# A change to a kernel

A Trainium2 kernel in Tile for eight cores. Each change is traced through the code before it is run; then its result is given, and at the end why.

## The inputs

From the reference program:

~~~python
kernel_name = 'mk_vit_tower_cls_d1_tok_img1024_r4_d35e48'
~~~

The reference program's inputs, by name, type and shape, before any split over the cores:

~~~text
x: bfloat16 [4, 512, 256, 4]
cls_tok: bfloat16 [1, 1, 256]
L0_tok_W0: bfloat16 [512, 256]
L0_tok_W1: bfloat16 [512, 256]
L0_tok_Wo: bfloat16 [256, 512]
L0_attn_Wq1: bfloat16 [256, 256]
L0_attn_Wq2: bfloat16 [256, 256]
L0_attn_Wk1: bfloat16 [256, 256]
L0_attn_Wk2: bfloat16 [256, 256]
L0_attn_Wv: bfloat16 [256, 512]
L0_attn_Wc: bfloat16 [512, 256]
L0_attn_lq1: bfloat16 [16, 16]
L0_attn_lk1: bfloat16 [16, 16]
L0_attn_lq2: bfloat16 [16, 16]
L0_attn_lk2: bfloat16 [16, 16]
L0_ffn_router_w: bfloat16 [64, 256]
L0_ffn_correction_bias: bfloat16 [64]
L0_ffn_up_w: bfloat16 [64, 256, 128]
L0_ffn_down_w: bfloat16 [64, 128, 256]
L0_ffn_shared_up_w: bfloat16 [256, 512]
L0_ffn_shared_down_w: bfloat16 [512, 256]
~~~

## The kernel

This version passes the check below.

~~~python
import contextlib
import math
import ml_dtypes
import numpy as np
import concourse.bass as bass
import concourse.tile as tile
from concourse import mybir
BF = mybir.dt.bfloat16
F32 = mybir.dt.float32
ALU = mybir.AluOpType
ACTF = mybir.ActivationFunctionType
AX = mybir.AxisListType
LAMBDA_INIT = 0.8 - 0.6 * math.exp(-0.3 * (2 - 1))
LN_EPS = 1e-5
NEG = -1.0e30
BIGMASK = 3.0e38
SAFE = 40.0
BSCALE = 33.0
def input_shard_spec():
    return {"x": (("core_a", "core_b"), None, None, None)}
def _consts():
    ident = np.eye(128, dtype=np.float32)
    bdm = np.zeros((128, 8, 32), np.float32)
    aug = np.zeros((128, 128), np.float32)
    for p in range(128):
        if p % 32 <= 16:
            for t in range(8):
                bdm[p, t, 4 * t + p // 32] = 1.0
    aug[0, 16::32] = -BSCALE
    hsel = np.zeros((128, 4), np.float32)
    for p in range(128):
        hsel[p, p // 32] = 1.0
    eye32 = np.zeros((128, 32), np.float32)
    eye32[:32] = np.eye(32)
    st = np.concatenate([ident, aug, bdm.reshape(128, 256), eye32, hsel], axis=1)
    m1 = np.zeros((2, 128, 256), np.float32)
    mm = np.zeros((2, 128, 64), np.float32)
    for par in range(2):
        for r in range(128):
            j, i = divmod(r, 64)
            for c in range(256):
                b, o = divmod(c, 128)
                o, kk = divmod(o, 64)
                ok = b < j or (b == j and kk <= i - (o == 1 and par == 0))
                if not ok:
                    m1[par, r, c] = NEG
        for k in range(128):
            o, kk = divmod(k, 64)
            for i in range(64):
                ok = kk <= i - (o == 1 and par == 0)
                if ok:
                    mm[par, k, i] = BIGMASK
    pt = np.concatenate([mm, m1], axis=2)
    rows = np.zeros((128, 129), np.float32)
    rows[16::32, 0] = 1.0
    for p in range(128):
        rows[p, 1 + 32 * (p // 32) : 33 + 32 * (p // 32)] = 1.0 / 32
    return st, pt, rows
def kernel(tc, ins, outs):
    nc = tc.nc
    PE, ACT, DVE, POOL, SP = nc.tensor, nc.scalar, nc.vector, nc.gpsimd, nc.sync
    out = outs[0]
    mm = PE.matmul
    class Pinned:
        def __init__(self, eng):
            self.eng = eng
        def __getattr__(self, name):
            f = getattr(self.eng, name)
            return lambda *a, **k: tc.keep_in_program_order(f(*a, **k))
    DVP = Pinned(DVE)
    nc.scalar.preload_act_table_set("natural_log_exp_and_others")
    st_np, pt_np, rows_np = _consts()
    st_dram = nc.inline_tensor(st_np.astype(ml_dtypes.bfloat16), name="st_const")
    pt_dram = nc.inline_tensor(pt_np.astype(ml_dtypes.bfloat16), name="pt_const")
    rows_dram = nc.inline_tensor(rows_np, name="rows_const")
    par = nc.partition_id() % 2
    with contextlib.ExitStack() as es:
        wp = es.enter_context(tc.sbuf_pool(name="wp", bufs=1))
        ps = es.enter_context(tc.psum_pool(name="ps", bufs=1))
        dr = es.enter_context(tc.tile_pool(name="dr", bufs=1, space=bass.MemoryType.DRAM))
        def PS(dtype=F32):
            return ps.tile([128, 2, 512 if dtype == F32 else 1024], dtype, tag="s", bufs=2, name="pss")
        def P1(shape, dtype=F32, tag="p", name="psx"):
            return ps.tile(shape, dtype, tag=tag, bufs=2 if tag == "p" else 1, name=name + tag)
        def W(shape, dtype, name, tag=None):
            return wp.tile(shape, dtype, name=name, tag=tag or name, bufs=1)
        stt = W([128, st_np.shape[1]], BF, "stt")
        ptt = W([128, pt_np.shape[2]], BF, "ptt")
        rows = W([128, 129], F32, "rows")
        x_sb = W([128, 4, 1024], BF, "x_sb", "t8")
        xv = ins["x"][0].rearrange("(n two) d e -> two n (d e)", two=2)
        wall = W([128, 3, 1024], BF, "wall", "w8")
        w0 = wall[:, 0, :].rearrange("p (t d) -> p t d", t=4)
        w1 = wall[:, 1, :].rearrange("p (t d) -> p t d", t=4)
        wo = wall[:, 2, :].rearrange("p (t e) -> p t e", t=2)
        def xload(eng, H, o):
            p_ = par if o == 0 else 1 - par
            eng.dma_start(
                out=x_sb[:, 2 * H + o, :],
                in_=xv[bass.ds(p_, 1), 128 * H : 128 * H + 128, :].rearrange("o n f -> (o n) f"),
            )
        ACT.dma_start(out=stt[:, 0:256], in_=st_dram[:, 0:256])
        cls = W([1, 256], BF, "cls")
        ACT.dma_start(out=cls[:], in_=ins["cls_tok"].rearrange("a b d -> (a b) d"))
        wn = {}
        for k, nm in enumerate(("Wq2", "Wq1", "Wk2", "Wk1")):
            t = W([128, 2, 256], BF, "n" + nm)
            (SP, ACT)[k % 2].dma_start(out=t[:], in_=ins["L0_attn_" + nm].rearrange("(t p) e -> p t e", p=128))
            wn[nm] = t
        SP.dma_start(out=w0, in_=ins["L0_tok_W0"].rearrange("(t p) d -> p t d", p=128))
        ACT.dma_start(out=w1, in_=ins["L0_tok_W1"].rearrange("(t p) d -> p t d", p=128))
        wvn = W([128, 2, 512], BF, "wvn")
        xload(SP, 0, 0)
        xload(SP, 0, 1)
        ACT.dma_start(out=wo, in_=ins["L0_tok_Wo"].rearrange("(t p) e -> p t e", p=128))
        xload(SP, 1, 0)
        xload(SP, 1, 1)
        SP.dma_start(out=wvn[:], in_=ins["L0_attn_Wv"].rearrange("(t p) e -> p t e", p=128))
        SP.dma_start(out=stt[:, 256:], in_=st_dram[:, 256:])
        SP.dma_start(out=rows[:], in_=rows_dram[:])
        SP.dma_start(out=ptt[:], in_=pt_dram[bass.ds(par, 1), :, :].rearrange("o p f -> (o p) f"))
        lam_in = W([128, 4, 256], BF, "lam_in")
        for k, nm in enumerate(("lq1", "lk1", "lq2", "lk2")):
            SP.dma_start(
                out=lam_in[:, k, :],
                in_=ins["L0_attn_" + nm].rearrange("h d -> (h d)").rearrange("(o f) -> o f", o=1).broadcast_to([128, 256]),
            )
        wc = W([128, 4, 256], BF, "wc")
        SP.dma_start(out=wc[:], in_=ins["L0_attn_Wc"].rearrange("(t p) e -> p t e", p=128))
        rw = W([64, 256], BF, "rw")
        SP.dma_start(out=rw[:], in_=ins["L0_ffn_router_w"][:, :])
        cbias = W([128, 64], BF, "cbias")
        SP.dma_start(out=cbias[:], in_=ins["L0_ffn_correction_bias"].rearrange("(o f) -> o f", o=1).broadcast_to([128, 64]))
        su = W([128, 2, 512], BF, "su")
        SP.dma_start(out=su[:], in_=ins["L0_ffn_shared_up_w"].rearrange("(p t) e -> p t e", t=2))
        sd = W([128, 4, 256], BF, "sd")
        SP.dma_start(out=sd[:], in_=ins["L0_ffn_shared_down_w"].rearrange("(t p) e -> p t e", p=128))
        wu = W([128, 64, 256], BF, "wu")
        wd = W([128, 64, 256], BF, "wd")
        uv = ins["L0_ffn_up_w"].rearrange("e (p t) i -> p e (t i)", t=2)
        dv = ins["L0_ffn_down_w"].rearrange("e i d -> i e d")
        for dst, v in ((wu, uv), (wd, dv)):
            for g in range(4):
                s = slice(16 * g, 16 * g + 16)
                SP.dma_start(out=dst[:, s, :], in_=v[:, s, :])
        ident = stt[:, 0:128]
        augr = stt[0:1, 128:256]
        bdm = stt[:, 256:512]
        eye32 = stt[0:32, 512:544]
        hsel = stt[:, 544:548]
        ones32 = rows[:, 1:129]
        mask01 = ptt[:, 0:64]
        mask1 = ptt[:, 64:320]
        wz = W([128, 512], BF, "wz")
        DVE.memset(wz[:], 0.0)
        pz = P1([128, 512], tag="m")
        for _ in range(10):
            mm(out=pz[:], lhsT=wz[:, 0:128], rhs=wz[:], start=True, stop=True)
        wqp = W([128, 2, 8, 4, 32], BF, "wqp")
        wkp = W([128, 2, 8, 4, 32], BF, "wkp")
        pct = W([128, 256], BF, "pct")
        bdv = W([128, 16, 2, 33], BF, "bdv")
        va = W([128, 4, 16, 33], BF, "va")
        DVE.memset(wqp[:], 0.0)
        DVE.memset(wkp[:], 0.0)
        eps_t = W([128, 1], F32, "eps_t")
        DVE.memset(eps_t[:], LN_EPS)
        LI = 1.0 - LAMBDA_INIT
        epsh = W([128, 1], F32, "epsh")
        DVE.memset(epsh[:], 32.0 * LN_EPS)
        POOL.memset(pct[:], 0.0)
        POOL.memset(va[:, :, :, 32:33], 1.0)
        for dst, pre in ((wqp, "Wq"), (wkp, "Wk")):
            for s in range(2):
                src = wn[pre + str(s + 1)][:].rearrange("p k (t h c) -> p k t h c", t=8, h=2)
                for kt in range(2):
                    POOL.tensor_copy(out=dst[:, kt, :, s::2, 0:16], in_=src[:, kt])
        POOL.memset(bdv[:], 0.0)
        pT0s = [W([128, 4, 2, 256], BF, f"pTa{i}") for i in range(3)]
        for i in range(3):
            POOL.memset(pT0s[i][:, :, :, 0:64], 0.0)
        grs = W([128, 2, 4], F32, "grs")
        for a, pre in enumerate(("Wq", "Wk")):
            pgr = P1([128, 4, 128])
            for s_ in range(2):
                for hf in range(2):
                    for kt in range(2):
                        w_ = wn[pre + str(s_ + 1)][:, kt, 128 * hf : 128 * hf + 128]
                        mm(out=pgr[:, 2 * s_ + hf, :], lhsT=w_, rhs=w_, start=kt == 0, stop=kt == 1)
            for i in range(4):
                r_ = slice(32 * i, 32 * i + 32)
                DVE.tensor_reduce(out=grs[r_, a, :], in_=pgr[r_, :, r_], axis=AX.X, op=ALU.add, apply_absolute_value=True)
        grm = W([128, 2], BF, "grm")
        DVE.tensor_reduce(out=grm[:], in_=grs[:], axis=AX.X, op=ALU.max)
        pf = P1([1, 2, 128], BF, tag="m")
        for a in range(2):
            PE.transpose(out=pf[:, a, :], in_=grm[:, a : a + 1], identity=ident)
        fl = W([1, 2], F32, "fl")
        DVE.tensor_reduce(out=fl[:], in_=pf[:], axis=AX.X, op=ALU.max)
        fbb = W([1, 1], BF, "fbb")
        DVE.tensor_tensor(out=fbb[:], in0=fl[:, 0:1], in1=fl[:, 1:2], op=ALU.add)
        fli = W([1, 1], mybir.dt.int32, "fli")
        DVE.tensor_scalar(out=fli[:], in0=fbb[:], scalar1=SAFE / BSCALE, scalar2=None, op0=ALU.is_gt)
        pnb = P1([128, 1], tag="m")
        mm(out=pnb[:], lhsT=augr, rhs=fbb[:], start=True, stop=True)
        nb = W([128, 1], F32, "nb")
        DVE.tensor_copy(out=nb[:], in_=pnb[:])
        negm = W([128, 8, 256], BF, "negm")
        POOL.tensor_copy(out=negm[:].rearrange("p t c -> p (t c)"), in_=nb[:].broadcast_to([128, 2048]))
        wallt = W([128, 3, 2, 512], BF, "wallt")
        w0t, w1t, xt = (wallt[:, i] for i in range(3))
        wot = W([128, 4, 256], BF, "wot")
        def ecopy(eng, o, i):
            if eng is ACT:
                ACT.copy(out=o, in_=i)
            else:
                DVE.tensor_copy(out=o, in_=i)
        xs = x_sb[:].rearrange("p j (d e) -> p j d e", e=4)
        pwt = PS(BF)[:].rearrange("p a (k t f) -> p a k t f", k=2, t=4)
        for a, wsrc in enumerate((w0, w1)):
            for kt in range(2):
                for t in range(4):
                    PE.transpose(out=pwt[:, a, kt, t, :], in_=wsrc[:, t, kt * 128 : kt * 128 + 128], identity=ident)
        for a in range(2):
            ACT.copy(out=wallt[:, a], in_=pwt[:, a].rearrange("p k t f -> p k (t f)"))
        def at(H, n, k=0):
            return slice(n * H + k, n * H + k + n) if isinstance(H, int) else bass.ds(n * H + k, n)
        def xtr(H, eng=DVE):
            pt = P1([128, 2, 2, 128], BF)
            for o in range(2):
                for kt in range(2):
                    PE.transpose(out=pt[:, kt, o, :], in_=xs[:, slice(2 * H + o, 2 * H + o + 1) if isinstance(H, int) else bass.ds(2 * H + o, 1), kt * 128 : kt * 128 + 128, 0].rearrange("p o c -> p (o c)"), identity=ident)
            ecopy(eng, xt[:, :, at(H, 256)], pt[:].rearrange("p k j f -> p k (j f)"))
        hid = W([128, 4, 512], BF, "hid")
        grelu = W([128, 4, 512], BF, "grelu")
        def mlp_mm(H, e2):
            c = at(H, 256)
            pgu = PS()[:].rearrange("p a (e c) -> p a e c", e=2)
            for w_, p_ in ((w0t, pgu[:, 0]), (w1t, pgu[:, 1])):
                for u in range(2):
                    et = 2 * e2 + u
                    for kt in range(2):
                        i_ = mm(out=p_[:, u, :], lhsT=w_[:, kt, et * 128 : et * 128 + 128], rhs=xt[:, kt, c], start=kt == 0, stop=kt == 1)
                        if u == 0 and kt == 0 and isinstance(H, int):
                            tc.keep_in_program_order(i_)
            return pgu
        def mlp_ev(H, e2, pgu, pin=False):
            c = at(H, 256)
            es_ = slice(2 * e2, 2 * e2 + 2)
            i_ = ACT.activation(out=grelu[:, es_, c], in_=pgu[:, 0], func=ACTF.Relu)
            if pin:
                tc.keep_in_program_order(i_)
            DVE.tensor_tensor(out=hid[:, es_, c], in0=pgu[:, 1], in1=grelu[:, es_, c], op=ALU.mult)
        def mlp(H):
            for e2 in range(2):
                mlp_ev(H, e2, mlp_mm(H, e2))
        def wotr_t():
            pt = P1([128, 4, 2, 128], BF)
            for et in range(4):
                for dt in range(2):
                    PE.transpose(out=pt[:, et, dt, :], in_=wo[:, dt, et * 128 : et * 128 + 128], identity=ident)
            return pt
        def wotr_c(pt, k, eng):
            ecopy(eng, wot[:, 2 * k : 2 * k + 2], pt[:, 2 * k : 2 * k + 2].rearrange("p e d f -> p e (d f)"))
        def rstd_from_var(dst, var, n, scale=1.0, bias=None):
            ACT.activation(out=dst, in_=var, func=ACTF.Ln, scale=scale, bias=(bias if bias is not None else eps_t)[0:n, :])
            ACT.activation(out=dst, in_=dst, func=ACTF.Exp, scale=-0.5)
        mhalf = W([128, 4], F32, "mhalf")
        POOL.memset(mhalf[:], -0.5)
        def rstd_pool(dst, var, n, eps):
            POOL.tensor_scalar(out=dst, in0=var, scalar1=eps, scalar2=None, op0=ALU.add)
            w_ = dst.shape[1]
            POOL.tensor_tensor(out=dst, in0=dst, in1=mhalf[0:n, 0:w_] if len(dst.shape) == 2 else mhalf[0:n, 0:w_].unsqueeze(2), op=ALU.pow)
        hnt = W([128, 2, 512], BF, "hnt")
        def lnh_a(H, x_=""):
            st = []
            one = P1([128, 2, 256], tag="a") if isinstance(H, int) and H == 1 else None
            for o in range(2):
                bn = W([128, 6], F32, f"bn{x_ or H}{o}")
                mv = W([128, 2], F32, f"mv{x_ or H}{o}")
                ph = P1([128, 256])[:] if one is None else one[:, o]
                for et in range(4):
                    hc = slice(256 * H + 128 * o, 256 * H + 128 * o + 128) if isinstance(H, int) else bass.ds(256 * H + 128 * o, 128)
                    mm(out=ph, lhsT=hid[:, et, hc], rhs=wot[:, et, :], start=et == 0, stop=et == 3)
                DVE.bn_stats(out=bn[:], in_=ph)
                DVE.bn_aggr(out=mv[:], in_=bn[:])
                st.append((ph, mv))
            return st
        def lnh_r(H, st, x_=""):
            hn = wp.tile([128, 2, 256], BF, tag="hn", bufs=2, name="hnx")
            rss = [W([128, 1], F32, f"rs{x_ or H}{o}") for o in range(2)]
            nb_ = W([128, 1], F32, f"nbb{x_ or H}")
            for o in range(2):
                rstd_from_var(rss[o][:], st[o][1][:, 1:2], 128)
            (ph0, mv0), (ph1, mv1) = st
            tc.keep_in_program_order(DVE.tensor_scalar(out=hn[:, 0, :], in0=ph0, scalar1=mv0[:, 0:1], scalar2=rss[0][:], op0=ALU.subtract, op1=ALU.mult))
            DVE.scalar_tensor_tensor(out=nb_[:], in0=mv1[:, 0:1], scalar=-1.0, in1=rss[1][:], op0=ALU.mult, op1=ALU.mult)
            ACT.activation(out=hn[:, 1, :], in_=ph1, func=ACTF.Identity, scale=rss[1][:], bias=nb_[:])
            return hn
        def lnh_b(H, hn):
            ho = hnt[:, :, at(H, 256)].rearrange("p k (a o i) -> p k o a i", o=2, i=64)
            for o in range(2):
                pt = P1([128, 2, 128], BF)
                for kt in range(2):
                    PE.transpose(out=pt[:, kt, :], in_=hn[:, o, kt * 128 : kt * 128 + 128], identity=ident)
                ecopy((DVE, ACT)[o], ho[:, :, o], pt[:].rearrange("p k (a i) -> p k a i", i=64))
        def lnh(H, x_=""):
            lnh_b(H, lnh_r(H, lnh_a(H, x_), x_))
        q2 = W([128, 8, 256], BF, "q2")
        hnt_own = hnt[:].rearrange("p k (j c) -> p k j c", c=128)[:, :, :, 0:64]
        def qproj(H, t4s=(0, 1), n=4):
            for t4 in t4s:
                pq = P1([128, n, 128])
                for u in range(n):
                    for kt in range(2):
                        mm(
                            out=pq[:, u, :].rearrange("p (j c) -> p j c", c=64),
                            lhsT=wqp[:, kt, n * t4 + u, :, :].rearrange("p a b -> p (a b)"),
                            rhs=hnt_own[:, kt, 2 * H : 2 * H + 2, :],
                            start=kt == 0,
                            stop=kt == 1,
                        )
                ts_ = slice(n * t4, n * t4 + n)
                o = q2[:, ts_, 128 * H : 128 * H + 128]
                DVE.scalar_tensor_tensor(out=o, in0=pq, scalar=0.25, in1=negm[:, ts_, 128 * H : 128 * H + 128], op0=ALU.mult, op1=ALU.add)
        def kproj(H, *t2s):
            for t2 in t2s:
                pk = P1([128, 2, 256])
                for u in range(2):
                    for kt in range(2):
                        mm(
                            out=pk[:, u, :],
                            lhsT=wkp[:, kt, 2 * t2 + u, :, :].rearrange("p a b -> p (a b)"),
                            rhs=hnt[:, kt, 256 * H : 256 * H + 256],
                            start=kt == 0,
                            stop=kt == 1,
                        )
                o = kt_sb[:, 2 * t2 : 2 * t2 + 2, 256 * H : 256 * H + 256]
                if t2 % 2 == 0:
                    ACT.activation(out=o, in_=pk[:], func=ACTF.Identity, bias=rows[:, 0:1])
                else:
                    DVE.tensor_scalar(out=o, in0=pk[:], scalar1=rows[:, 0:1], scalar2=None, op0=ALU.add)
        bnc = W([1, 6], F32, "bnc")
        mvc = W([1, 2], F32, "mvc")
        rsc = W([1, 1], F32, "rsc")
        hnc = W([1, 256], BF, "hnc")
        hnct = W([128, 2], BF, "hnct")
        bdk = W([128, 8, 32], BF, "bdk")
        def clskey():
            DVE.bn_stats(out=bnc[:], in_=cls[:])
            DVE.bn_aggr(out=mvc[:], in_=bnc[:])
            rstd_from_var(rsc[:], mvc[:, 1:2], 1)
            DVE.tensor_scalar(out=hnc[:], in0=cls[:], scalar1=mvc[:, 0:1], scalar2=rsc[:], op0=ALU.subtract, op1=ALU.mult)
        def clskey_t():
            pt = P1([128, 2, 2], BF, tag="m")
            for kt in range(2):
                PE.transpose(out=pt[:, kt, 0:1], in_=hnc[:, kt * 128 : kt * 128 + 128], identity=ident[0:1, 0:1])
            DVE.tensor_copy(out=hnct[:], in_=pt[:, :, 0])
        def clskey_b(x_=""):
            pkc = P1([128, 8], tag="m")
            for t in range(8):
                for kt in range(2):
                    mm(out=pkc[:, t : t + 1], lhsT=wkp[:, kt, t, :, :].rearrange("p a b -> p (a b)"), rhs=hnct[:, kt : kt + 1], start=kt == 0, stop=kt == 1)
            kcs = W([128, 8], F32, "kcs" + x_)
            DVE.tensor_scalar(out=kcs[:], in0=pkc[:], scalar1=rows[:, 0:1], scalar2=None, op0=ALU.add)
            DVE.tensor_tensor(
                out=bdk[:],
                in0=kcs[:].unsqueeze(2).broadcast_to([128, 8, 32]),
                in1=bdm.rearrange("p (t c) -> p t c", c=32),
                op=ALU.mult,
            )
        xtr(0)
        clskey()
        p0 = mlp_mm(0, 0)
        p1 = mlp_mm(0, 1)
        mlp_ev(0, 0, p0)
        pw = wotr_t()
        wotr_c(pw, 1, DVE)
        mlp_ev(0, 1, p1)
        wotr_c(pw, 0, ACT)
        xtr(1, ACT)
        clskey_t()
        lp = W([128, 2, 256], F32, "lp")
        POOL.tensor_tensor(out=lp[:, 0, :], in0=lam_in[:, 0, :], in1=lam_in[:, 1, :], op=ALU.mult)
        POOL.tensor_tensor(out=lp[:, 1, :], in0=lam_in[:, 2, :], in1=lam_in[:, 3, :], op=ALU.mult)
        unsafe = nc.values_load(fli[0:1, 0:1], min_val=0, max_val=1)
        with tc.If(unsafe > 0):
            with tc.For_i(0, 2) as Hr:
                xtr(Hr)
                mlp(Hr)
                lnh(Hr, "f")
            clskey_b("f")
            mx = W([128, 2, 32], F32, "mx")
            maug = W([128, 2, 8, 4, 32], BF, "maug", "kt8")
            POOL.memset(maug[:], 0.0)
            scs = W([128, 2, 32], F32, "scs")
            with tc.For_i(0, 8) as t:
                pq = P1([128, 256])
                pk = P1([128, 512], tag="a")
                for kt in range(2):
                    wq_ = wqp[:, kt, bass.ds(t, 1), :, :].rearrange("p o a b -> p (o a b)")
                    mm(out=pq[:].rearrange("p (j c) -> p j c", c=64), lhsT=wq_, rhs=hnt_own[:, kt, :, :], start=kt == 0, stop=kt == 1)
                for kt in range(2):
                    wk_ = wkp[:, kt, bass.ds(t, 1), :, :].rearrange("p o a b -> p (o a b)")
                    mm(out=pk[:], lhsT=wk_, rhs=hnt[:, kt, :], start=kt == 0, stop=kt == 1)
                qf = W([128, 256], BF, "qf")
                kf = W([128, 512], BF, "kf", "xf")
                DVE.tensor_scalar(out=qf[:], in0=pq[:], scalar1=0.25, scalar2=None, op0=ALU.mult)
                ACT.copy(out=kf[:], in_=pk[:])
                for H in range(2):
                    psc = P1([128, 4], tag="m")
                    mm(out=psc[:], lhsT=qf[:, H * 128 : H * 128 + 128], rhs=bdk[:, bass.ds(t, 1), bass.ds(4 * t, 4)].rearrange("p o c -> p (o c)"), start=True, stop=True)
                    DVE.tensor_copy(out=scs[:, H, bass.ds(4 * t, 4)], in_=psc[:])
                    nk = 256 * (H + 1)
                    for i in range(4):
                        p1 = P1([128, nk])
                        r_ = slice(32 * i, 32 * i + 32)
                        mm(out=p1[:], lhsT=qf[r_, H * 128 : H * 128 + 128], rhs=kf[r_, 0:nk], start=True, stop=False)
                        mm(out=p1[:, nk - 256 : nk], lhsT=ident, rhs=mask1, start=False, stop=True)
                        DVE.tensor_reduce(out=mx[:, H, bass.ds(4 * t + i, 1)], in_=p1[:], axis=AX.X, op=ALU.max)
            for H in range(2):
                DVE.tensor_tensor(out=mx[:, H, :], in0=mx[:, H, :], in1=scs[:, H, :], op=ALU.max)
                DVE.tensor_scalar(
                    out=maug[:, H, :, :, 16:17], in0=mx[:, H, :].rearrange("p (t i o) -> p t i o", i=4, o=1), scalar1=-1.0, scalar2=None, op0=ALU.mult
                )
            for t in range(8):
                pm = P1([128, 2, 128], BF)
                for H in range(2):
                    PE.transpose(out=pm[:, H, :], in_=maug[:, H, t, :, :].rearrange("p a b -> p (a b)"), identity=ident)
                DVE.tensor_copy(out=negm[:, t, :], in_=pm[:].rearrange("p a b -> p (a b)"))
        kt_sb = W([128, 8, 512], BF, "kt_sb", "kt8")
        rwt = W([128, 2, 64], BF, "rwt")
        def rwtr():
            ptw = P1([128, 2, 64], BF, tag="m")
            for kt in range(2):
                PE.transpose(out=ptw[:, kt, :], in_=rw[:, kt::2], identity=ident[0:64, 0:64])
            DVE.tensor_copy(out=rwt[:], in_=ptw[:])
        def psum_pool(dst, src, w, name):
            while w > 1:
                w //= 2
                o = dst if w == 1 else W([128, 2, 16, w], F32, f"{name}{w}", {16: "yt", 8: "h2"}.get(w, f"hs{w}"))[:]
                tc.keep_in_program_order(POOL.tensor_tensor(out=o, in0=src[:, :, :, 0:w], in1=src[:, :, :, w : 2 * w], op=ALU.add))
                src = o
        wv = W([128, 2, 512], BF, "wv")
        wvm = W([128, 2, 16], F32, "wvm")
        def vproj(H):
            pv = PS()
            for k in range(2):
                j = 2 * H + k
                for kt in range(2):
                    i_ = mm(out=pv[:, k, :], lhsT=hnt[:, kt, j * 128 : j * 128 + 128], rhs=wv[:, kt, :], start=kt == 0, stop=kt == 1)
                    if H == 0 and k == 0:
                        tc.keep_in_program_order(i_)
            ACT.copy(out=va[:, 2 * H : 2 * H + 2, :, 0:32], in_=pv[:].rearrange("p k (h c) -> p k h c", c=32))
        ls = W([128, 2, 16], F32, "ls")
        le = W([128, 2, 16], F32, "le")
        nlam = W([128, 16], F32, "nlam")
        def lam():
            tc.keep_in_program_order(ACT.activation(out=le[:], in_=ls[:], func=ACTF.Exp))
            DVE.scalar_tensor_tensor(out=nlam[:], in0=le[:, 1, :], scalar=-LAMBDA_INIT, in1=le[:, 0, :], op0=ALU.add, op1=ALU.subtract)
        def clsval():
            pvc = P1([32, 512], tag="m")
            for kt in range(2):
                tc.keep_in_program_order(
                    mm(out=pvc[:], lhsT=hnct[:, kt : kt + 1].broadcast_to([128, 32]), rhs=wv[:, kt, :], start=kt == 0, stop=kt == 1)
                )
            vcs = W([32, 512], F32, "vcs", "wvn")
            ACT.copy(out=vcs[:], in_=pvc[:])
            for s in range(2):
                e_s = eye32.rearrange("p (h s) -> p h s", s=2)[:, :, s : s + 1]
                POOL.tensor_tensor(
                    out=bdv[0:32, :, s, 0:32],
                    in0=vcs[:].rearrange("p (h c) -> p h c", c=32),
                    in1=e_s.broadcast_to([32, 16, 32]),
                    op=ALU.mult,
                )
                POOL.tensor_copy(out=bdv[0:32, :, s, 32:33], in_=e_s)
        pT1s = [W([128, 2, 4, 512], BF, f"pTb{i}", tg) for i, tg in enumerate(("t8", "w8", "qbd"))]
        for i in range(3):
            DVE.memset(pT1s[i][:, :, :, 0:64], 0.0)
        yt = W([128, 4, 258], BF, "yt")
        h2 = W([128, 3, 256], F32, "h2")
        bdv_f = bdv[:].rearrange("p h s c -> p (h s c)")
        pah = []
        def PA():
            if not pah:
                pah.append(P1([128, 2, 256], tag="a"))
            return pah[0]
        def clsscores(H):
            psc = P1([32, 128], tag="m")
            for t in range(8):
                mm(out=psc[:], lhsT=bdk[:, t, :], rhs=q2[:, t, 128 * H : 128 * H + 128], start=t == 0, stop=t == 7)
            ACT.activation(out=pct[0:32, 128 * H : 128 * H + 128], in_=psc[:], func=ACTF.Exp)
        def resid(H):
            for et in range(4):
                mm(
                    out=PA()[:, H, :], lhsT=hid[:, et, H * 256 : H * 256 + 128], rhs=wot[:, et, :], start=(H == 0 and et == 0), stop=False, skip_group_check=True
                )
        def HT(n):
            H, tt = divmod(n, 4)
            return H, tt, (pT0s if H == 0 else pT1s)[tt % 3], 2 * H + 1
        def unit(n, k):
            H, tt, pT, nb_ = HT(n)
            nc_ = 64 + 128 * nb_
            s_ = PS()
            pr = k % 2
            us = (0, 1) if H == 0 else (k // 2,)
            off = 0
            for u in us:
                t = 2 * tt + u
                for j in (nb_,) + tuple(range(nb_)):
                    w_ = 64 if j == nb_ else 128
                    for e in range(2):
                        r_ = slice(32 * (2 * pr + e), 32 * (2 * pr + e) + 32)
                        mm(
                            out=s_[:, e, off : off + w_],
                            lhsT=kt_sb[r_, t, 128 * j : 128 * j + 128],
                            rhs=q2[r_, t, 128 * H + 128 - w_ : 128 * H + 128],
                            start=True,
                            stop=True,
                        )
                    off += w_
            if H == 0:
                ACT.activation(out=pT[:, 2 * pr : 2 * pr + 2, :, 64:256], in_=s_[:, :, 0 : 2 * nc_].rearrange("p s (t c) -> p s t c", t=2), func=ACTF.Exp)
            else:
                ACT.activation(out=pT[:, us[0], 2 * pr : 2 * pr + 2, 64:512], in_=s_[:, :, 0:nc_], func=ACTF.Exp)
        def mask(n, k, eng):
            H, tt, pT, nb_ = HT(n)
            if H == 0:
                dg = pT[:, 2 * k : 2 * k + 2].rearrange("p i t (g c) -> p (i t) g c", c=64)[:, :, 1:3, :]
            else:
                dg = pT[:, k].rearrange("p i (g c) -> p i g c", c=64)[:, :, 1::5, :]
            eng.tensor_tensor(out=dg, in0=dg, in1=mask01.unsqueeze(1).unsqueeze(1).broadcast_to([128, 4, 2, 64]), op=ALU.min)
        ST = [dict() for _ in range(8)]
        def pv(n):
            H, tt, pT, nb_ = HT(n)
            c = slice(128 * H, 128 * H + 128)
            ng = nb_ + 1
            py = P1([128, 2, 4, 33])
            ST[n]["py"] = py
            if 3 <= n < 7:
                for _ in range(3):
                    mm(out=py[:].rearrange("p u s c -> p (u s c)"), lhsT=wz[:, 0:128], rhs=wz[:, 0:264], start=True, stop=True, skip_group_check=True)
            for u in range(2):
                for g in range(ng):
                    for i in range(4):
                        mm(
                            out=py[:, u, i, :],
                            lhsT=(pT[:, i, u] if H == 0 else pT[:, u, i])[:, 128 * ((g + 1) % ng) : 128 * ((g + 1) % ng) + 128],
                            rhs=va[:, g, 4 * tt + 2 * u + i // 2, :],
                            start=u == 0 and g == 0 and i == 0,
                            stop=False,
                            skip_group_check=True,
                        )
            for u in range(2):
                t = 2 * tt + u
                mm(
                    out=py[:, u].rearrange("p s c -> p (s c)"), lhsT=pct[:, c], rhs=bdv_f[:, t * 132 : t * 132 + 132], start=False, stop=True, skip_group_check=True
                )
        def comb(n):
            H, tt, pT, nb_ = HT(n)
            pyv = ST[n]["py"][:].rearrange("p t s c -> p (t s) c")
            rec = wp.tile([128, 8], F32, tag="rec", bufs=2, name="rec")
            DVE.reciprocal(out=rec[:], in_=pyv[:, :, 32])
            recv = rec[:].rearrange("p (h s) -> p h s", s=2)
            DVE.tensor_tensor(out=recv[:, :, 1], in0=recv[:, :, 1], in1=nlam[:, 4 * tt : 4 * tt + 4], op=ALU.mult)
            yn = wp.tile([128, 8, 32], F32, tag="yn", bufs=2, name="yn")
            DVE.tensor_tensor(out=yn[:], in0=pyv[:, :, 0:32], in1=rec[:].unsqueeze(2).broadcast_to([128, 8, 32]), op=ALU.mult)
            ynv = yn[:].rearrange("p (h s) c -> p h s c", s=2)
            y = wp.tile([128, 4, 32], F32, tag="ycur", bufs=3, name="ycur")
            (POOL if n in (4, 5, 6) else DVE).tensor_tensor(out=y[:], in0=ynv[:, :, 0, :], in1=ynv[:, :, 1, :], op=ALU.add)
            sq = wp.tile([128, 4, 32], F32, tag="sq", bufs=2, name="sq")
            (DVE if n in (3, 7) else POOL).tensor_tensor(out=sq[:], in0=y[:], in1=y[:], op=ALU.mult)
            ST[n]["y"], ST[n]["sq"] = y, sq
        def ssr(n):
            ss = wp.tile([128, 4], F32, tag="ss", bufs=3, name="ss")
            DVE.tensor_reduce(out=ss[:], in_=ST[n]["sq"][:], axis=AX.X, op=ALU.add)
            ST[n]["ss"] = ss
        def ybf(n):
            ss, y = ST[n]["ss"], ST[n]["y"]
            rstd_from_var(ss[:], ss[:], 128, bias=epsh)
            yb = wp.tile([128, 4, 32], BF, tag="yb", bufs=3, name="yb")
            DVE.scalar_tensor_tensor(
                out=yb[:], in0=y[:], scalar=LI * math.sqrt(32.0), in1=ss[:].unsqueeze(2).broadcast_to([128, 4, 32]), op0=ALU.mult, op1=ALU.mult
            )
            ST[n]["yb"] = yb
        def trp(n):
            H, tt, pT, nb_ = HT(n)
            ptr = P1([128, 128], BF, tag="m")
            PE.transpose(out=ptr[:], in_=ST[n]["yb"][:].rearrange("p h c -> p (h c)"), identity=ident)
            DVE.tensor_copy(out=yt[:, tt, 128 * H : 128 * H + 128], in_=ptr[:])
        def wcm(n):
            H, tt, pT, nb_ = HT(n)
            mm(out=PA()[:, H, :], lhsT=yt[:, tt, 128 * H : 128 * H + 128], rhs=wc[:, tt, :], start=False, stop=tt == 3, skip_group_check=True)
        cq = {}
        def clsq_a():
            pvt = P1([128, 4], tag="m")
            for ct in range(4):
                for kt in range(2):
                    mm(out=pvt[:, ct : ct + 1], lhsT=wv[:, kt, 128 * ct : 128 * ct + 128], rhs=hnct[:, kt : kt + 1], start=kt == 0, stop=kt == 1)
            nlt = W([128, 4, 4], F32, "nlt")
            DVE.tensor_tensor(
                out=nlt[:], in0=nlam[:].rearrange("p (a b) -> p a b", b=4), in1=hsel.unsqueeze(1).broadcast_to([128, 4, 4]), op=ALU.mult
            )
            ol = W([128, 4], F32, "ol")
            DVE.tensor_reduce(out=ol[:], in_=nlt[:], axis=AX.X, op=ALU.add)
            ycl = W([128, 4], F32, "ycl")
            DVE.scalar_tensor_tensor(out=ycl[:], in0=ol[:], scalar=1.0, in1=pvt[:], op0=ALU.add, op1=ALU.mult)
            sqc = W([128, 4], F32, "sqc")
            DVE.tensor_tensor(out=sqc[:], in0=ycl[:], in1=ycl[:], op=ALU.mult)
            cq["y"], cq["sq"] = ycl, sqc
        def clsq_b():
            ycl, sqc = cq["y"], cq["sq"]
            pvr = P1([128, 4], tag="m")
            mm(out=pvr[:], lhsT=ones32, rhs=sqc[:], start=True, stop=True)
            ssc = W([128, 4], F32, "ssc")
            rstd_from_var(ssc[:], pvr[:], 128)
            DVE.scalar_tensor_tensor(out=yt[:, :, 256:257], in0=ycl[:].unsqueeze(2), scalar=LI, in1=ssc[:].unsqueeze(2), op0=ALU.mult, op1=ALU.mult)
        def clsq_c():
            pc = P1([1, 256], tag="m")
            for ct in range(4):
                mm(out=pc[:], lhsT=yt[:, ct, 256:257], rhs=wc[:, ct, :], start=ct == 0, stop=ct == 3)
            DVE.tensor_tensor(out=h2[0:1, 2, :], in0=pc[:], in1=cls[:], op=ALU.add)
        NTS = (129, 128)
        xf = W([128, 3, 256], BF, "xf")
        xfts = [W([128, 2, 130], BF, f"xft{H}") for H in range(2)]
        mv2 = W([128, 3, 2], F32, "mv2")
        rs2 = W([128, 3], F32, "rs2")
        POOL.memset(mv2[:], 1.0)
        def ln2_a(q):
            src = h2[:, q, :]
            DVE.tensor_copy(out=src, in_=PA()[:, q, :])
            bn2 = W([128, 6], F32, f"bn2{q}")
            DVE.bn_stats(out=bn2[:], in_=src)
            DVE.bn_aggr(out=mv2[:, q, :], in_=bn2[:])
            c = slice(q, 3, 2) if q == 0 else slice(1, 2)
            rstd_from_var(rs2[:, c], mv2[:, c, 1], 128)
            DVE.tensor_scalar(out=xf[:, q, :], in0=src, scalar1=mv2[:, q, 0:1], scalar2=rs2[:, q : q + 1], op0=ALU.subtract, op1=ALU.mult)
            if q == 0:
                DVE.tensor_scalar(
                    out=xf[0:1, 2, :], in0=h2[0:1, 2, :], scalar1=mv2[0:1, 2, 0:1], scalar2=rs2[0:1, 2:3], op0=ALU.subtract, op1=ALU.mult
                )
        def ln2_c():
            bn2 = W([1, 6], F32, "bn22")
            DVE.bn_stats(out=bn2[:], in_=h2[0:1, 2, :])
            DVE.bn_aggr(out=mv2[0:1, 2, :], in_=bn2[:])
        def ln2_b(H):
            pt = P1([128, 2, 130], BF, tag="m")
            for kt in range(2):
                PE.transpose(out=pt[:, kt, 0:128], in_=xf[:, H, kt::2], identity=ident)
                if H == 0:
                    PE.transpose(out=pt[:, kt, 128:129], in_=xf[0:1, 2, kt::2], identity=ident[0:1, 0:1])
            DVE.tensor_copy(out=xfts[H][:, :, 0 : NTS[H]], in_=pt[:, :, 0 : NTS[H]])
        BIG = -3.0e38
        cbss = [None, None]
        def route(H):
            nq = 2 - H
            DV = DVE
            xft = xfts[H]
            def lvl(shape, name, dtype=F32):
                return W(shape, dtype, f"{name}_{H}", "rt_" + name)
            ns = [128, 1][:nq]
            ee = lvl([128, nq, 64], "ee")
            pl = P1([128, 2, 64], tag="m")
            for q in range(nq):
                for kt in range(2):
                    l = xft[:, kt, 0:128] if q == 0 else xft[:, kt, 128:129].broadcast_to([128, 128])
                    mm(out=pl[:, q, :], lhsT=l, rhs=rwt[:, kt, :], start=kt == 0, stop=kt == 1)
            sc = lvl([128, nq, 64], "sc")
            ACT.activation(out=ee[:], in_=pl[:, 0:nq, :], func=ACTF.Exp, scale=-1.0)
            ACT.activation(out=ee[:], in_=ee[:], func=ACTF.Ln, bias=1.0)
            ACT.activation(out=sc[:], in_=ee[:], func=ACTF.Exp, scale=-1.0)
            sfc = lvl([128, nq, 64], "sfc")
            DV.tensor_tensor(out=sfc[:], in0=sc[:], in1=cbias[:].unsqueeze(1).broadcast_to([128, nq, 64]), op=ALU.add)
            yield
            sv = sfc[:].rearrange("p q (g e) -> p (q g) e", e=8)
            G = 8 * nq
            hi, lo = lvl([128, G, 4], "hi1"), lvl([128, G, 4], "lo1")
            DV.tensor_tensor(out=hi[:], in0=sv[:, :, 0:4], in1=sv[:, :, 4:8], op=ALU.max)
            DV.tensor_tensor(out=lo[:], in0=sv[:, :, 0:4], in1=sv[:, :, 4:8], op=ALU.min)
            w = 4
            while w > 1:
                w //= 2
                nh, x2, l2, nl = (lvl([128, G, w], f"{a}{w}") for a in ("nh", "x2", "l2", "nl"))
                DV.tensor_tensor(out=nh[:], in0=hi[:, :, 0:w], in1=hi[:, :, w : 2 * w], op=ALU.max)
                DV.tensor_tensor(out=x2[:], in0=hi[:, :, 0:w], in1=hi[:, :, w : 2 * w], op=ALU.min)
                DV.tensor_tensor(out=l2[:], in0=lo[:, :, 0:w], in1=lo[:, :, w : 2 * w], op=ALU.max)
                DV.tensor_tensor(out=nl[:], in0=x2[:], in1=l2[:], op=ALU.max)
                hi, lo = nh, nl
            gs = lvl([128, nq, 8], "gs")
            DV.tensor_tensor(out=gs[:], in0=hi[:].rearrange("p (q g) o -> p q (g o)", q=nq), in1=lo[:].rearrange("p (q g) o -> p q (g o)", q=nq), op=ALU.add)
            yield
            g8, g8r, gm, m8 = (lvl([128, nq, 8], a) for a in ("g8", "g8r", "gm", "m8"))
            msk, mr, sel, cw = (lvl([128, nq, 64], a) for a in ("msk", "mr", "sel", "cw"))
            den = lvl([128, 2], "den")
            cbf = lvl([128, nq, 64], "cbf", BF)
            for q in range(nq):
                DV.max(out=g8[:, q, :], in_=gs[:, q, :])
            DV.memset(g8[:, :, 4:8], BIG)
            for q in range(nq):
                DV.match_replace(out=g8r[:, q, :], in_to_replace=g8[:, q, :], in_values=gs[:, q, :], imm_value=-2.0e38)
            DV.tensor_tensor(out=gm[:], in0=g8r[:], in1=gs[:], op=ALU.not_equal)
            DV.tensor_tensor(
                out=msk[:].rearrange("p q (g e) -> p q g e", e=8),
                in0=sfc[:].rearrange("p q (g e) -> p q g e", e=8),
                in1=gm[:].unsqueeze(3).broadcast_to([128, nq, 8, 8]),
                op=ALU.mult,
            )
            yield
            for q in range(nq):
                DV.max(out=m8[:, q, :], in_=msk[:, q, :])
                DV.match_replace(out=mr[:, q, :], in_to_replace=m8[:, q, :], in_values=msk[:, q, :], imm_value=-2.0e38)
            DV.tensor_tensor(out=sel[:], in0=mr[:], in1=msk[:], op=ALU.not_equal)
            DV.tensor_tensor(out=cw[:], in0=sel[:], in1=sc[:], op=ALU.mult)
            DV.tensor_reduce(out=den[:, 0:nq], in_=cw[:], axis=AX.X, op=ALU.add)
            DV.tensor_scalar(out=den[:, 0:nq], in0=den[:, 0:nq], scalar1=1e-20, scalar2=1.0 / 2.5, op0=ALU.add, op1=ALU.mult)
            DV.reciprocal(out=den[:, 0:nq], in_=den[:, 0:nq])
            DV.tensor_tensor(out=cbf[:], in0=cw[:], in1=den[:, 0:nq].unsqueeze(2).broadcast_to([128, nq, 64]), op=ALU.mult)
            ct_ps = P1([64, 130], BF, tag="m")
            for q in range(nq):
                n = ns[q]
                PE.transpose(out=ct_ps[:, q * 128 : q * 128 + n], in_=cbf[0:n, q, :], identity=ident[0:n, 0:n])
            ctb = lvl([64, 130], "ctb", BF)
            NT = NTS[H]
            DV.tensor_copy(out=ctb[:, 0:NT], in_=ct_ps[:, 0:NT])
            cdr = dr.tile([64, NT], BF, name=f"cdr{H}")
            SP.dma_start(out=cdr[:], in_=ctb[:, 0:NT])
            cbs = []
            for g in range(4):
                cbg = wp.tile([128, 16, NT], BF, tag=("grelu", "wqp", "negm", "wkp")[g], bufs=1, name=f"cbg{H}")
                SP.dma_start(
                    out=cbg[:].rearrange("p e t -> p (e t)"),
                    in_=cdr[16 * g : 16 * g + 16, :].rearrange("e t -> (e t)").rearrange("(o f) -> o f", o=1).broadcast_to([128, 16 * NT]),
                )
                cbs.append(cbg)
            cbss[H] = cbs
        psum_pool(wvm[:].unsqueeze(3), wvn[:].rearrange("p t (h c) -> p t h c", c=32), 32, "wvs")
        tc.keep_in_program_order(POOL.tensor_scalar(out=wvm[:], in0=wvm[:], scalar1=1.0 / 32, scalar2=None, op0=ALU.mult))
        for kt in range(2):
            tc.keep_in_program_order(
                POOL.tensor_tensor(
                    out=wv[:, kt, :].rearrange("p (h c) -> p h c", c=32),
                    in0=wvn[:, kt, :].rearrange("p (h c) -> p h c", c=32),
                    in1=wvm[:, kt, :].unsqueeze(2).broadcast_to([128, 16, 32]),
                    op=ALU.subtract,
                )
            )
        psum_pool(ls[:].unsqueeze(3), lp[:].rearrange("p s (h c) -> p s h c", c=16), 16, "lps")
        def rplace(H, places):
            m = []
            for tg, n in places:
                t_ = W([128, n, 130 - 2 * H], BF, f"r{H}{tg}", tg)
                m += [(t_, k) for k in range(n)]
            return m
        rmap = [None, None]
        rmap[0] = rplace(0, (("pTa0", 12), ("pTa1", 12), ("pTa2", 12), ("hid", 12), ("wallt", 20)))
        rmap[1] = rplace(1, (("t8", 32), ("w8", 32), ("qbd", 4)))
        GU = (3, 4)
        def ups_mm(H, out, e):
            for kt in range(2):
                l = su[:, kt, e * 128 : e * 128 + 128] if e < 4 else wu[:, e - 4, kt * 128 : kt * 128 + 128]
                mm(out=out, lhsT=l, rhs=xfts[H][:, kt, 0 : NTS[H]], start=kt == 0, stop=kt == 1)
        def ups1(H, e0):
            NT, w_ = NTS[H], GU[H]
            pu = P1([128, 512])
            for u in range(w_):
                ups_mm(H, pu[:, NT * u : NT * u + NT], e0 + u)
            t_, k = rmap[H][e0]
            DVP.tensor_scalar(
                out=t_[:, k : k + w_, 0:NT], in0=pu[:, 0 : w_ * NT].rearrange("p (u c) -> p u c", c=NT), scalar1=0.0, scalar2=None, op0=ALU.max
            )
        def ups(H, e0):
            NT, w_ = NTS[H], GU[H]
            pu = PS()
            n = min(2 * w_, 68 - e0)
            for u in range(n):
                c_ = NT * (u % w_)
                ups_mm(H, pu[:, u // w_, c_ : c_ + NT], e0 + u)
            t_, k = rmap[H][e0]
            if n == 2 * w_:
                o = t_[:, k : k + n, 0:NT].rearrange("p (a u) c -> p a u c", a=2)
                ACT.activation(out=o, in_=pu[:, :, 0 : w_ * NT].rearrange("p a (u c) -> p a u c", c=NT), func=ACTF.Relu)
            else:
                assert n <= w_
                ACT.activation(out=t_[:, k : k + n, 0:NT], in_=pu[:, 0, 0 : n * NT].rearrange("p (u c) -> p u c", c=NT), func=ACTF.Relu)
        st0 = lnh_a(0)
        hn0 = lnh_r(0, st0)
        p0 = mlp_mm(1, 0)
        p1 = mlp_mm(1, 1)
        lnh_b(0, hn0)
        mlp_ev(1, 0, p0, True)
        mlp_ev(1, 1, p1, True)
        if True:
            kproj(0, 0)
            qproj(0, (0,), 2)
            unit(0, 0)
            kproj(0, 1)
            qproj(0, (1,), 2)
            unit(0, 1)
            clsval()
            st1 = lnh_a(1)
            unit(1, 0)
            mask(0, 0, DVE)
            kproj(0, 2)
            qproj(0, (2,), 2)
            vproj(0)
            hn1 = lnh_r(1, st1)
            unit(1, 1)
            mask(0, 1, DVE)
            clskey_b()
            kproj(0, 3)
            qproj(0, (3,), 2)
            lam()
            clsscores(0)
            lnh_b(1, hn1)
            pv(0)
            mask(1, 0, DVE)
            mask(1, 1, DVE)
            comb(0)
            rwtr()
            clsq_a()
            qproj(1, (0,))
            ssr(0)
            for n in (2, 3):
                unit(n, 0)
                pv(n - 1)
                unit(n, 1)
                mask(n, 0, DVE)
                comb(n - 1)
                ybf(n - 2)
                mask(n, 1, DVE)
                kproj(1, n - 2)
                ssr(n - 1)
                trp(n - 2)
                if n == 2:
                    clsq_b()
                    resid(0)
                    qproj(1, (1,))
                else:
                    clsscores(1)
                    vproj(1)
                    clsq_c()
                    resid(1)
                wcm(n - 2)
            unit(4, 0)
            for n in (4, 5, 6, 7):
                unit(n, 1)
                if n > 4:
                    mask(n - 1, 1, DVE)
                pv(n - 1)
                if n != 5:
                    ybf(n - 2)
                unit(n, 2)
                if n != 5:
                    trp(n - 2)
                comb(n - 1)
                mask(n, 0, DVE)
                if n != 5:
                    wcm(n - 2)
                unit(n, 3)
                ssr(n - 1)
                if n == 4:
                    ybf(3)
                    kproj(1, 2, 3)
                    trp(3)
                    wcm(3)
                    ln2_c()
                    ln2_a(0)
                elif n == 5:
                    ln2_b(0)
                    for _ in route(0):
                        pass
                if n < 7:
                    unit(n + 1, 0)
                if n > 5:
                    for k in range(2):
                        ups1(0, 6 * (n - 6) + 3 * k)
            mask(7, 1, DVE)
            pv(7)
            ybf(6)
            comb(7)
            trp(6)
            ssr(7)
            wcm(6)
            ybf(7)
            trp(7)
            wcm(7)
            ln2_a(1)
            ln2_b(1)
            for e in range(12, 48, 6):
                ups(0, e)
        pos = [P1([128, 2, 130], tag="p", name="po"), P1([128, 260], tag="p", name="po")]
        def downs(H, g, cbs):
            NT = NTS[H]
            t_, k_ = rmap[H][4 * g]
            r = t_[:, k_ : k_ + 4, 0:NT]
            hh = wp.tile([128, 4, 130], BF, tag="hh", bufs=4, name="hh")
            if g == 0:
                ACT.activation(out=hh[:, :, 0:NT], in_=r, func=ACTF.Square)
            elif g % 2 == (1 if H == 0 else 0):
                k = 4 * g - 4
                tt = wp.tile([128, 4, 130], BF, tag="tt", bufs=4, name="tt")
                ACT.activation(out=tt[:, :, 0:NT], in_=r, func=ACTF.Square)
                DVE.tensor_tensor(out=hh[:, :, 0:NT], in0=tt[:, :, 0:NT], in1=cbs[k // 16][:, k % 16 : k % 16 + 4, :], op=ALU.mult)
            elif False:
                DVE.tensor_tensor(out=hh[:, :, 0:NT], in0=r, in1=r, op=ALU.mult)
            else:
                k = 4 * g - 4
                tt = wp.tile([128, 4, 130], BF, tag="tt", bufs=4, name="tt")
                DVE.tensor_tensor(out=tt[:, :, 0:NT], in0=r, in1=cbs[k // 16][:, k % 16 : k % 16 + 4, :], op=ALU.mult)
                DVE.tensor_tensor(out=hh[:, :, 0:NT], in0=tt[:, :, 0:NT], in1=r, op=ALU.mult)
            for u in range(4):
                e = 4 * g + u
                if H == 1:
                    r_ = sd[:, e, :] if g == 0 else wd[:, e - 4, :]
                    mm(out=pos[1][:, 0:256], lhsT=hh[:, u, 0:NT], rhs=r_, start=e == 0, stop=e == 67, skip_group_check=True)
                    continue
                for dt in range(2):
                    l = sd[:, e, dt * 128 : dt * 128 + 128] if g == 0 else wd[:, e - 4, dt * 128 : dt * 128 + 128]
                    mm(out=pos[H][:, dt, 0:NT], lhsT=l, rhs=hh[:, u, 0:NT], start=(e == 0 and dt == 0), stop=e == 67, skip_group_check=True)
        every = W([128, 2, 8, 256], BF, "every", "kt8")
        ov = out[:, 1:513, :].rearrange("b (q p r) d -> q p b (r d)", q=2, r=2)
        def tail(H):
            NT = NTS[H]
            fin = W([128, 256], BF, f"fin{H}")
            if H == 1:
                DVE.tensor_tensor(out=fin[:], in0=pos[1][:, 0:256], in1=h2[:, H, :], op=ALU.add)
            else:
                ot = W([128, 2, 130], BF, f"ot{H}")
                ACT.copy(out=ot[:, :, 0:NT], in_=pos[H][:, :, 0:NT])
                pt = P1([128, 2, 128], BF, tag="m")
                for dt in range(2):
                    PE.transpose(out=pt[:, dt, :], in_=ot[:, dt, 0:128], identity=ident)
                DVE.tensor_tensor(out=fin[:], in0=pt[:].rearrange("p d f -> p (d f)"), in1=h2[:, H, :], op=ALU.add)
            with tc.collective(replica_groups=[list(range(8))], shared_outs=[every[:, H]], sems=1) as cc:
                (recv,) = cc.sems
                cc.remote_dma_broadcast_einops(every[:, H], fin[:], remote_sem=recv, repeat="R p f -> S p R f")
                cc.wait_inc(recv, 16, acquire=[every[:, H]])
            ev = every[:, H].rearrange("p (b r) d -> p b (r d)", r=2)
            for r in range(2):
                (SP, ACT)[r].dma_start(out=ov[H, :, 2 * r : 2 * r + 2], in_=ev[:, 2 * r : 2 * r + 2])
            if H == 0:
                finc = W([1, 256], BF, "finc")
                ptc = P1([1, 2, 128], BF, tag="m")
                for dt in range(2):
                    PE.transpose(out=ptc[:, dt, :], in_=ot[:, dt, 128:129], identity=ident)
                DVE.tensor_tensor(out=finc[:], in0=ptc[:].rearrange("p d f -> p (d f)"), in1=h2[0:1, 2, :], op=ALU.add)
                SP.dma_start(out=out[:, 0, :], in_=finc[:].unsqueeze(1).broadcast_to([1, 4, 256]))
        cb0 = cbss[0]
        for _ in route(1):
            pass
        cb1 = cbss[1]
        for e in range(48, 68, 6):
            ups(0, e)
        for g in range(5):
            downs(0, g, cb0)
        for g in range(9):
            ups(1, 8 * g)
            for k in (5 + 2 * g, 6 + 2 * g):
                if k < 17:
                    downs(0, k, cb0)
        tail(0)
        for g in range(17):
            downs(1, g, cb1)
        tail(1)
~~~

## The check

Each version is built for the chip and then run in the instruction-level simulator with its race detector on. The run must end, and the outputs must be finite and agree with the reference within bounds. A version can fail by a data race, a semaphore race, a deadlock, NaN or inf, wrong values, a read of memory that it has not written, or a refusal by the build. The simulator fills memory that was never written with NaN and refuses most reads of bytes that still belong to an earlier tile. Tile gives a tile its slot at its first write; tiles of one tag take their slots in the order in which the code first writes them, while other ready work may be reordered; a deadlock over slots is found when the kernel is built.

## Change 1, to the kernel above

~~~diff
--- before.py
+++ after.py
@@ -578,7 +578,7 @@
             ST[n]["ss"] = ss
         def ybf(n):
             ss, y = ST[n]["ss"], ST[n]["y"]
-            rstd_from_var(ss[:], ss[:], 128, bias=epsh)
+            POOL.tensor_scalar(out=ss[:], in0=ss[:], scalar1=32.0 * LN_EPS, scalar2=-0.5, op0=ALU.add, op1=ALU.pow)
             yb = wp.tile([128, 4, 32], BF, tag="yb", bufs=3, name="yb")
             DVE.scalar_tensor_tensor(
                 out=yb[:], in0=y[:], scalar=LI * math.sqrt(32.0), in1=ss[:].unsqueeze(2).broadcast_to([128, 4, 32]), op0=ALU.mult, op1=ALU.mult
~~~

### Trace

1. The diff has one hunk, inside `ybf(n)`. It removes `rstd_from_var(ss[:], ss[:], 128, bias=epsh)`, which was two ScalarE activations (Ln with scale 1.0 and bias `epsh`, then Exp with scale -0.5), and puts one `POOL.tensor_scalar` in its place, in place on `ss`, with add of `32.0 * LN_EPS` and pow of -0.5. It touches the tile `ss` (tag "ss", bufs=3, [128,4] F32). No PSUM bank, shape or index changes. `epsh` loses its only reader.

2. Arithmetic. The old pair gave exp(-0.5 * ln(ss + epsh)), where `DVE.memset(epsh[:], 32.0 * LN_EPS)` fixes epsh at 3.2e-4. The new line gives (ss + 3.2e-4)^-0.5. These are the same function. With op0 add and op1 pow in order, scalar1 goes to the add and scalar2 to the pow, as in `op0=ALU.add, op1=ALU.mult` in `route`, where `scalar1=1e-20, scalar2=1.0 / 2.5`. The following `scalar=LI * math.sqrt(32.0)` restores the factor for a sum rather than a mean: sqrt(32)/sqrt(S + 32 eps) = 1/sqrt(S/32 + eps). The values agree.

3. Could the base be negative or zero, so that pow yields NaN or inf? `ss` is a sum of `sq`, and `sq` is `y*y`, so S >= 0 and the base is at least 3.2e-4. The result is at most about 56. Finite.

4. Is the operand legal for GpSimd? `ss` comes from `wp.tile([128, 4], F32, tag="ss", bufs=3, name="ss")` in the pool made by `tc.sbuf_pool(name="wp", bufs=1)`, so it is SBUF; the bar on GpSimd touching PSUM is not met. Both scalars are immediates, which need no pointer operand.

5. Is pow legal as op1 of a POOL tensor_scalar with an immediate? The printed code has `rstd_pool`, which does `POOL.tensor_scalar(... op0=ALU.add)` and then `POOL.tensor_tensor(... op=ALU.pow)` with a tile `mhalf` of -0.5. A search for callers of `rstd_pool` finds none: only the definition and the memset of `mhalf` run. So no executed line of the passing kernel uses ALU.pow, and the split form raises the question whether the fused one was refused. The Trainium skill does not say which ALU operations GpSimd's tensor_scalar takes. The split may equally be a choice about precision or cost. This stays a residual build risk; nothing printed shows a refusal.

6. Ordering. `ssr(n)` writes `ss` by `DVE.tensor_reduce`; `ybf(n)` then reads and writes it on POOL; the `scalar_tensor_tensor` on DVE reads it. All are ordinary tile accesses, so the waits DVE to POOL and POOL to DVE are generated. In-place with one instruction is elementwise at identical addresses, [128,4] to [128,4], so each element is read before its own write. The old Exp also ran in place.

7. Slots of "ss". The first writes are in `ssr(0)`, `ssr(1)`, up to `ssr(7)`. Trip n=2: `ybf(0)`, then `ssr(1)`. Trip n=4: `ybf(2)`, `ssr(3)`, `ybf(3)`. Trip n=5: `ssr(4)`, no ybf. Trip n=6: `ybf(4)`, `ssr(5)`. Trip n=7: `ybf(5)`, `ssr(6)`; then `ybf(6)`, `ssr(7)`, `ybf(7)`. At most two are live against three slots, and every release needs only earlier accessors.

8. Could POOL's in-order queue form a cycle? POOL's neighbours include the `sq` multiply for n other than 3 and 7, the `y` add for n in 4, 5, 6, the writes of `bdv` in `clsval`, and the early pinned work through `psum_pool` and the `wv` subtract. At n=6 the program has `pv(5)`, `ybf(4)`, `comb(5)`: the new POOL instruction for 4 needs `ssr(4)`, issued in trip 5, which needs `sq` of 4, an earlier POOL instruction. `comb(5)` needs `yn` slots, whose readers are earlier. Every dependency points backward in program order. The pinned POOL instructions all come before `ybf(0)` in the code.

9. Does a POOL-to-POOL link arise across cores? `sq` goes through DVE before `ss`, and each partition stays its own, so no Q7 core reads another's partitions.

10. `epsh` is now written and never read. A written tile without readers is like `mhalf`, whose callers are absent, and that one builds. ACT table use shrinks; Ln and Exp remain elsewhere.

11. Weighing: arithmetic, slots and order hold. The riskiest access is the POOL rewrite of `ss` between two DVE instructions, closed by the tracked tile accesses from `DVE.tensor_reduce(out=ss[:] ...` to `in1=ss[:].unsqueeze(2)`. The one open matter is acceptance of fused add and pow on POOL, which would show as a build refusal. The forecast is a pass.

Verdict before the run: it passes the check (chance of passing: 85 in 100).

### Result

The version was refused by the build.

~~~text
AssertionError: tensor_scalar on nc.gpsimd: op0=add and op1=pow must each be one of bypass, add, subtract, mult, max, min, is_equal, is_gt, is_ge, is_le, is_lt, the Pool engine's TENSOR_SCALAR op set (neuron-cc: NCC_IXCG966 "Instruction engine check failed (Pool)"; a bit-vector op pair is a Vector-engine-only form there, NCC_IBIR766). not_equal and the bit-vector ops run on nc.vector.tensor_scalar; divide, pow, mod and abs_max on neither engine's tensor_scalar
~~~

## Trying a fix

Step 5 left this open: in `ybf`, `POOL.tensor_scalar` has op0=add, which is allowed, and op1=pow, which the message excludes from both engines' tensor_scalar. The repair must keep the root on POOL; `rstd_pool` does, with add in `tensor_scalar` and pow in `tensor_tensor` against `mhalf`.

~~~diff
--- before.py
+++ after.py
@@ -579,5 +579,5 @@
         def ybf(n):
             ss, y = ST[n]["ss"], ST[n]["y"]
-            POOL.tensor_scalar(out=ss[:], in0=ss[:], scalar1=32.0 * LN_EPS, scalar2=-0.5, op0=ALU.add, op1=ALU.pow)
+            rstd_pool(ss[:], ss[:], 128, 32.0 * LN_EPS)
             yb = wp.tile([128, 4, 32], BF, tag="yb", bufs=3, name="yb")
             DVE.scalar_tensor_tensor(
~~~

No tensor_scalar then carries pow. `ss` and `mhalf[0:128, 0:4]` are both [128, 4] F32 in SBUF, and the helper's two POOL instructions keep each partition in place, so slots and tracked order hold. `mhalf` is filled before `ybf(0)`. The new risk is pow in POOL's `tensor_tensor`, which no executed line has shown; the message names only tensor_scalar, and the printed helper is written for this split. A pass is likely. Chance of passing: 90 in 100.

The patched version passed the check.

The pass confirms the split form: add in `tensor_scalar` and pow in POOL's `tensor_tensor` both build, and values, slots and order hold, though the patched version was not run on a chip. The patch cures the fault and keeps the root on POOL. It gives up the single fused instruction, so each `ybf` issues two POOL instructions. No other printed `tensor_scalar` carries pow; `epsh` stays filled without a reader.

## Why change 1 failed

The deciding rule comes from the build's message: in a Pool `tensor_scalar`, each op is tested against that instruction's own set, whatever the operands and immediates are; add is in the set and pow is not. Before the change, `ybf` took its root by `rstd_from_var`, two ScalarE activations, so no pow reached a `tensor_scalar`. Moving the fused line to DVE would not have helped. Slots, order and values play no part.

On a chip. The build refuses this version, so no program exists and nothing reaches a chip.

The trace in hindsight. Step 5 asked the right question, whether "pow legal as op1 of a POOL tensor_scalar", then left it as a residual risk because "nothing printed shows a refusal". That lets the absence of a printed rule count in favour of the instruction. The passing code held a warning: `rstd_pool` gives the pow to `POOL.tensor_tensor` with the tile `mhalf`, filled with -0.5 for that purpose alone, although an immediate would have saved the tile. Step 5 saw this split and that nothing calls `rstd_pool`, yet held that it "may equally be" a matter of "precision or cost". The patched version shows that the helper's form builds, which the failing version could not show. Step 4 checked memory and immediates and left the op itself to step 5. Step 2 supported the order of the two ops with `route`'s `op1=ALU.mult`, which is on DVE and says nothing of pow on POOL. The full op set appears only in the message, so the code gave strong suspicion and not proof. Step 11 named the refusal as its open matter but forecast a pass, and it gave the first place among the risks to the POOL rewrite of `ss`, which played no part.

To carry over. When a change moves arithmetic to a Pool `tensor_scalar`, check each of op0 and op1 against that instruction's own op set; pow in a `tensor_tensor` does not make it legal there, and a helper that splits the two ops and keeps a constant tile is a sign that the fused form may be refused.
